# A change to a kernel

A Trainium2 kernel in Tile. Each change is traced through the code before it is run; then its result is given, and at the end why.

## The inputs

From the reference program:

~~~python
kernel_name = 'mk_gnn_preln_d2_gnn_r8_118a41'
~~~

The reference program's inputs, by name, type and shape:

~~~text
x: float32 [12500, 128]
src: int32 [200000]
dst: int32 [200000]
edge_attr_50: float32 [200000, 50]
L0_gnn_W_rel: float32 [128, 128]
L0_gnn_W_root: float32 [128, 128]
L0_gnn_b_rel: float32 [128]
L1_gnn_We1: float32 [50, 128]
L1_gnn_be1: float32 [128]
L1_gnn_We2: float32 [128, 128]
L1_gnn_be2: float32 [128]
L1_gnn_Wn1: float32 [128, 128]
L1_gnn_bn1: float32 [128]
L1_gnn_Wn2: float32 [128, 128]
L1_gnn_bn2: float32 [128]
~~~

## The kernel

This version passes the check below. Parts that the changes do not touch are left out, as marked.

~~~python
import math
from contextlib import ExitStack
import concourse.bass as bass
import concourse.tile as tile
from concourse import mybir
from concourse.bass import ds
from concourse.masks import make_identity
from concourse._compat import with_exitstack
F32 = mybir.dt.float32
I32 = mybir.dt.int32
AF = mybir.ActivationFunctionType
ALU = mybir.AluOpType
AX = mybir.AxisListType
PSUM = bass.MemoryType.PSUM
DRAM = bass.MemoryType.DRAM
P = 128
D = 128
GT = 8
GE = GT * P
W = 128
WG = 512
GL = 4
NB = 4
HB = 6
OB = 3
EG = 2
XB = 4
FB = 4
EP = 51
EPS = 1e-5
def batches_of(n_nodes):
    batches = []
    n0 = 0
    while n0 < n_nodes:
        nt = min(NB, (n_nodes - n0) // P)
        rows = P if nt else n_nodes - n0
        nt = max(nt, 1)
        batches.append((n0, rows, nt))
        n0 += rows * nt
    return batches
def last_groups(n_nodes, n_edges):
    ng = -(-n_edges // GE)
    groups = []
    for end in range(NB * P, n_nodes + NB * P, NB * P):
        share = min(end / n_nodes, 1.0)
        edges = share * n_edges + 5 * math.sqrt(n_edges * share * (1 - share)) + 16
        groups.append(min(ng - 1, -(-math.ceil(edges) // GE) - 1))
    return groups
def starts_needed(n_nodes, n_edges):
    ng = -(-n_edges // GE)
    need = [0] * ng
    for b, e in enumerate(last_groups(n_nodes, n_edges)):
        for g in range(e + 1, ng):
            need[g] = min((b + 1) * NB * P, n_nodes)
    return need
@with_exitstack
def kernel_body(
    ctx: ExitStack,
    tc: tile.TileContext,
    n_edges: int,
    x: bass.AP,
    src_t: bass.AP,
    dst_t: bass.AP,
    ef_t: bass.AP,
    need: bass.AP,
    w_rel_t: bass.AP,
    w_root_t: bass.AP,
    b_rel: bass.AP,
    we1: bass.AP,
    be1: bass.AP,
    we2: bass.AP,
    be2: bass.AP,
    wn1: bass.AP,
    bn1: bass.AP,
    wn2: bass.AP,
    bn2: bass.AP,
    out: bass.AP,
):
    nc = tc.nc
    N = x.shape[0]
    EF = we1.shape[0]
    assert EF <= EP == ef_t.shape[0]
    NT = src_t.shape[1]
    NG = NT // GT
    NW = -(-N // WG)
    assert NG <= 512 and N + W <= NW * WG
    ready = last_groups(N, n_edges)
    NBT = len(ready)
    batches = [(b * NB * P, min(NB, -(-(N - b * NB * P) // P))) for b in range(NBT)]
    FG = min(NG, NBT + FB)
    def rows_of(ap, n0, rows, nt):
        return ap[n0 : n0 + rows * nt, :].rearrange("(t p) d -> p t d", p=rows)
    def all_rows(t, rows, nt):
        return t.unsqueeze(1).to_broadcast([P, NB, D])[:rows, :nt, :]
    const = ctx.enter_context(tc.tile_pool(name="const", bufs=1))
    dram = ctx.enter_context(tc.tile_pool(name="dram", bufs=1, space=DRAM))
    def single(shape, name, dtype=F32):
        return const.tile(shape, dtype, name=name)
    h0_d = dram.tile([N, D], F32, name="h0_d")
    h1_d = dram.tile([N, D], F32, name="h1_d")
    agg = single([P, NW * WG], "agg")
    keep = single([P, -(-N // P), D], "keep")
    src_sb = single([P, NT], "src_sb", I32)
    rel = single([P, NG, GT], "rel")
    base_i = single([1, NG], "base_i", I32)
    bad_i = single([1, 1], "bad_i", I32)
    w_root_sb, w_rel_sb = single([D, D], "w_root_sb"), single([D, D], "w_rel_sb")
    we1_sb, we2_sb = single([EF, D], "we1_sb"), single([D, D], "we2_sb")
    wn1_sb, wn2_sb = single([D, D], "wn1_sb"), single([D, D], "wn2_sb")
    be1_sb, bn1_sb = single([D, 1], "be1_sb"), single([D, 1], "bn1_sb")
    be2_sb = single([P, D], "be2_sb")
    b_rel_r, bn2_r = single([1, NB, D], "b_rel_r"), single([1, NB, D], "bn2_r")
    ident, iota = single([P, P], "ident"), single([P, WG], "iota")
    eps, ones_c, ones_r = single([P, 1], "eps"), single([P, 1], "ones_c"), single([1, P], "ones_r")
    zero = single([P, 1], "zero")
    with (
        tc.tile_pool(name="fast", bufs=1) as fp,
        tc.tile_pool(name="fast_ps", bufs=1, space=PSUM) as pp,
    ):
        def many(n, shape, name, dtype=F32):
            return [fp.tile(shape, dtype, name=f"{name}{i}") for i in range(n)]
        base_f, need_f, count = (many(1, [1, NG], n)[0] for n in ("base_f", "need_f", "count"))
        inside_n, = many(1, [P, 1], "inside_n")
        total, = many(1, [1, 2], "total")
        hs = many(HB, [P, GT, D], "hs")
        oh = many(OB, [P, GT, W], "oh")
        ef = many(2, [P, EG * GE], "ef")
        dst_i = ef[1][:, :NT].bitcast(I32).rearrange("p (g t) -> p g t", t=GT)
        hid = many(2, [P, GT * P], "hid")
        st, mv = many(2, [P, NB, 6], "st"), many(2, [P, NB, 2], "mv")
        sd, rs, nm = many(2, [P, NB], "sd"), many(2, [P, NB], "rs"), many(2, [P, NB], "nm")
        stn, mvn = many(3, [P, NB, 6], "stn"), many(3, [P, NB, 2], "mvn")
        sdn, rsn, nmn = (many(3, [P, NB], n) for n in ("sdn", "rsn", "nmn"))
        xt = many(XB, [P, NB, D], "xt")
        hT = many(1, [P, NB, P], "hT")
        h0 = many(3, [P, NB, D], "h0")
        h1 = h0[:2]
        hid2 = many(1, [P, NB * P], "hid2")
        ot = xt[:3]
        assert NT <= EG * GE
        io_b, ap0, ap1, b3 = (pp.tile([P, WG], F32, name=f"bank{i}") for i in range(4))
        hp_b, wp_b = (pp.tile([P, 2 * WG], F32, name=f"pair{i}") for i in range(2))
        io, ap = io_b[:, :W], [ap0[:, :W], ap1[:, :W]]
        op = b3.rearrange("p (t d) -> p t d", d=D)
        wp = wp_b.rearrange("p (t d) -> p t d", d=D)
        tp = wp_b[:, :WG].rearrange("p (t d) -> p t d", d=P)
        rp = wp_b[:, WG:].rearrange("p (t d) -> p t d", d=D)
        b4 = hp_b[:, :WG]
        AB = len(ap)
        V, A, T, G, S = nc.vector, nc.scalar, nc.tensor, nc.gpsimd, nc.sync
        sems, counts, seen, done = {}, {}, {}, {}
        def inc(ins, sem, by=1):
            if sem not in sems:
                sems[sem], counts[sem] = tc.alloc_semaphore(f"s_{sem}"), 0
            ins.then_inc(sems[sem], by)
            counts[sem] += by
            return sem, counts[sem]
        def at(engine, *needs):
            best = {}
            for need_ in needs:
                if need_ is not None:
                    best[need_[0]] = max(best.get(need_[0], 0), need_[1])
            for sem, n in best.items():
                if n > seen.get((engine.engine, sem), 0):
                    seen[engine.engine, sem] = n
                    engine.wait_ge(sems[sem], n)
        tiles_of = [min(GT, -(-(n_edges - g * GE) // P)) for g in range(NG)]
        def fetch(layer, g):
            k = layer * NG + g
            at(G, done["src", 0 if g < 8 else 1], done.get(("ap", k - HB)))
            if layer:
                at(G, *(done["h1 out", b] for b in range(max(0, NBT - 2), NBT)))
            elif g >= FG:
                at(G, *(done["h0 out", b] for b in range(max(0, NBT - 3), NBT)))
            for t in range(tiles_of[g]):
                ins = G.indirect_dma_start(
                    out=hs[k % HB][:, t, :], out_offset=None,
                    in_=h1_d if layer else x if g < FG else h0_d,
                    in_offset=bass.IndirectOffsetOnAxis(
                        ap=src_sb[:, g * GT + t : g * GT + t + 1], axis=0
                    ),
                )
                done["hs", k] = inc(ins, f"hs{k % HB}", 16)
        def compare(layer, g):
            n = tiles_of[g]
            k = layer * NG + g
            at(V, done.get(("ap", k - OB)), done["rel"])
            return V.tensor_tensor(
                oh[k % OB][:, :n, :],
                io.unsqueeze(1).to_broadcast([P, n, W]),
                rel[:, g, :n].unsqueeze(2).to_broadcast([P, n, W]),
                ALU.is_equal,
            )
        def stats(xr, n, rows, st_, mv_, sd_, free):
            at(V, *free)
            for t in range(n):
                ins = V.bn_stats(st_[:rows, t, :], xr[:rows, t, :])
            at(V, inc(ins, "dve"))
            for t in range(n):
                ins = V.bn_aggr(mv_[:rows, t, :], st_[:rows, t, :])
            at(A, inc(ins, "dve"))
            ins = A.activation(sd_[:rows, :n], mv_[:rows, :n, 1], AF.Sqrt, bias=eps[:rows])
            return inc(ins, "act")
        def scales(n, rows, mv_, sd_, rs_, nm_, deviations):
            at(V, deviations)
            ins = V.reciprocal(rs_[:rows, :n], sd_[:rows, :n])
            at(V, inc(ins, "dve"))
            ins = V.scalar_tensor_tensor(
                nm_[:rows, :n], mv_[:rows, :n, 0], -1.0, rs_[:rows, :n], op0=ALU.mult, op1=ALU.mult
            )
            return inc(ins, "dve")
        def normalized(h, xr, n, rows, rs_, nm_):
            for t in range(n):
                ins = A.activation(
                    h[:rows, t, :], xr[:rows, t, :], AF.Relu,
                    bias=nm_[:rows, t : t + 1], scale=rs_[:rows, t : t + 1],
                )
            return inc(ins, "act")
        pending, later, clock = [], [], [0]
        def push(unit):
            clock[0] += 1
            unit[0]()
            while pending:
                pending.pop()()
            pending.append(unit[1])
            while later and later[0][0] <= clock[0]:
                later.pop(0)[1]()
        def norm(g, c):
            n = min(NB, tiles_of[g] - c * NB)
            xr = hs[g % HB][:, c * NB : (c + 1) * NB, :]
            dev = []
            def first():
                dev.append(stats(xr, n, P, st[c], mv[c], sd[c], (done["hs", g], done.get(("h", c)))))
            def second():
                at(A, scales(n, P, mv[c], sd[c], rs[c], nm[c], *dev))
                done["h", c] = done["h of", g] = normalized(xr, xr, n, P, rs[c], nm[c])
            return first, second
        def load(g):
            n = min(EG, NG - g)
            e = ef[g // EG % 2]
            at(S, done.get(("hp", g - EG - 1)), done["inside"])
            ins = S.dma_start(out=e[:EP, : n * GE], in_=ef_t[:, g * GE : (g + n) * GE])
            done["ef", g // EG] = inc(ins, f"ef{g // EG % 2}", 16)
        def hidden(g):
            n = tiles_of[g] * P
            at(T, done["ef", g // EG], done.get(("hid", g - 1)), done["const"])
            e = ef[g // EG % 2][:EF, g % EG * GE : (g % EG + 1) * GE]
            for c in range(0, n, WG):
                m = min(WG, n - c)
                ins = T.matmul(hp_b[:, c : c + m], we1_sb, e[:, c : c + m], start=True, stop=True)
            done["hp", g] = inc(ins, "pe")
            at(A, done["hp", g], done.get(("wp", g - 2)))
            ins = A.activation(hid[g % 2][:, :n], hp_b[:, :n], AF.Silu, bias=be1_sb)
            done["hid", g] = inc(ins, "act")
        def weigh(g):
            n = tiles_of[g]
            at(T, done["hid", g], done.get(("msg", g - 1)), done["keep", NBT - 1])
            for t in range(n):
                ins = T.matmul(
                    wp[:, t, :], hid[g % 2][:, t * P : (t + 1) * P], we2_sb, start=True, stop=True
                )
            done["wp", g] = inc(ins, "pe")
            compare(1, g)
            at(V, done["wp", g])
            w, h = wp[:, :n, :], hs[(NG + g) % HB][:, :n, :]
            ins = V.tensor_add(w, w, be2_sb.unsqueeze(1).to_broadcast([P, n, D]))
            at(V, inc(ins, "dve"), done["hs", NG + g])
            done["msg", g] = inc(V.tensor_mul(h, w, h), "dve")
        def scatter(layer, g):
            k = layer * NG + g
            if layer:
                at(T, done["msg", g])
            else:
                at(T, done["h of", g] if g < FG else done["hs", k], done["oh", k])
            at(T, done.get(("add", k - AB)))
            for t in range(tiles_of[g]):
                ins = T.matmul(
                    ap[k % AB], hs[k % HB][:, t, :], oh[k % OB][:, t, :],
                    start=(t == 0), stop=(t == tiles_of[g] - 1),
                )
            done["ap", k] = inc(ins, "pe")
        firsts = {}
        def add(layer, g):
            k = layer * NG + g
            if g % GL == 0:
                _, firsts[k] = nc.values_load_multi_w_load_instructions(
                    base_i[0:1, g : min(g + GL, NG)],
                    engines=[mybir.EngineType.DVE], min_val=0, max_val=N - 1,
                )
            at(V, done["ap", k], done.get(("add", k - 1)), done["agg"])
            window = agg[:, ds(firsts[k - g % GL][g % GL], W)]
            done["add", k] = inc(V.tensor_add(window, window, ap[k % AB]), "dve")
            return done["add", k]
        def node_dma(b, sb, dram_, sem, load, second=None):
            n0, nt = batches[b]
            whole = min(nt, (N - n0) // P)
            if whole:
                parts = [(S, sb[:, :whole, :], rows_of(dram_, n0, P, whole))]
            else:
                parts = []
            if whole < nt:
                left = N - n0 - whole * P
                parts.append((second or S, sb[:left, whole, :], dram_[n0 + whole * P : N, :]))
            for engine, chip, memory in parts:
                o, i = (chip, memory) if load else (memory, chip)
                last = inc(engine.dma_start(out=o, in_=i), sem, 16)
            return last
        def node_load(b):
            at(S, done.get(("kept", b - XB)))
            done["xt", b] = node_dma(b, xt[b % XB], x, f"xt{b % XB}", True)
        def node_root(b):
            n0, nt = batches[b]
            xr, h, i = xt[b % XB], h0[b % 3], b % 2
            dev = []
            def first():
                dev.append(
                    stats(xr, nt, P, stn[i], mvn[i], sdn[i], (done["xt", b], done.get(("h0", b - 2))))
                )
            def second():
                at(A, scales(nt, P, mvn[i], sdn[i], rsn[i], nmn[i], *dev))
                at(A, done.get(("h0 out", b - 3)), done.get(("tp", b - 3)))
                done["h0", b] = normalized(h, xr, nt, P, rsn[i], nmn[i])
                at(S, done["h0", b])
                done["h0 out", b] = node_dma(b, h, h0_d, f"h0out{b % 3}", False)
                at(T, done["h0", b], done.get(("hT", b - 1)), done["ident"])
                for t in range(nt):
                    ins = T.transpose(tp[:, t, :], h[:, t, :], ident)
                done["tp", b] = inc(ins, "pe")
                later.append((clock[0] + 2, lambda: node_root_b(b)))
            return first, second
        def node_root_b(b):
            n0, nt = batches[b]
            at(A, done["tp", b], done.get(("rp", b - 1)))
            done["hT", b] = inc(A.copy(hT[0][:, :nt, :], tp[:, :nt, :]), "act")
            later.append((clock[0] + 1, lambda: node_root_c(b)))
        def node_root_c(b):
            n0, nt = batches[b]
            at(T, done["hT", b], done.get(("kept", b - 1)), done["const"])
            for t in range(nt):
                ins = T.matmul(rp[:, t, :], hT[0][:, t, :], w_root_sb, start=True, stop=True)
            done["rp", b] = inc(ins, "pe")
            later.append((clock[0] + 2, lambda: node_root_d(b)))
        def node_root_d(b):
            n0, nt = batches[b]
            t0 = n0 // P
            at(V, done["rp", b])
            ins = V.tensor_add(keep[:, t0 : t0 + nt, :], rp[:, :nt, :], xt[b % XB][:, :nt, :])
            done["kept", b] = inc(ins, "dve")
            if b + XB < NBT:
                node_load(b + XB)
        def node_sum(b):
            n0, nt = batches[b]
            t0 = n0 // P
            at(T, done.get(("keep", b - 1)), done["const"], done["ones"])
            T.matmul(op[:, :nt, :], ones_r, b_rel_r[:, :nt, :], start=True, stop=False)
            at(T, done["add", ready[b]])
            for t in range(nt):
                s = n0 + t * P
                ins = T.matmul(
                    op[:, t, :], agg[:, s : s + P], w_rel_sb, start=False, stop=(t == nt - 1)
                )
            done["op", b] = inc(ins, "pe")
            at(V, done["op", b], done["kept", b])
            o = op[:, :nt, :]
            ins = V.tensor_add(o, o, keep[:, t0 : t0 + nt, :])
            done["dev", b] = stats(
                op, nt, P, stn[2], mvn[2], sdn[2], (inc(ins, "dve"), done.get(("h1", b - 1)))
            )
            ins = V.memset(agg[:, n0 : n0 + nt * P], 0.0)
            done["agg"] = inc(ins, "dve")
        def node_norm(b):
            n0, nt = batches[b]
            at(A, scales(nt, P, mvn[2], sdn[2], rsn[2], nmn[2], done["dev", b]))
            if b < 2:
                at(A, *(done["h0 out", b] for b in range(max(0, NBT - 3), NBT)))
            else:
                at(A, done["h1 out", b - 2], done["keep", b - 2])
            done["h1", b] = normalized(h1[b % 2], op, nt, P, rsn[2], nmn[2])
        def node_store(b):
            at(S, done["h1", b])
            if b == NBT - 1:
                at(A, done["h1", b])
            done["h1 out", b] = node_dma(b, h1[b % 2], h1_d, f"h1out{b % 2}", False, A)
        def node_keep(b):
            n0, nt = batches[b]
            t0 = n0 // P
            at(V, done["h1", b])
            ins = V.tensor_add(keep[:, t0 : t0 + nt, :], op[:, :nt, :], h1[b % 2][:, :nt, :])
            done["keep", b] = inc(ins, "dve")
        def node_hidden(b):
            n0, nt = batches[b]
            m = nt * P
            at(T, done["add", NG + ready[b]], done.get(("ot", b - 1)), done["keep", NBT - 1])
            ins = T.matmul(b3[:, :m], wn1_sb, agg[:, n0 : n0 + m], start=True, stop=True)
            at(A, inc(ins, "pe"), done.get(("out mm", b - 1)))
            ins = A.activation(hid2[0][:, :m], b3[:, :m], AF.Silu, bias=bn1_sb)
            done["hid2", b] = inc(ins, "act")
        def node_out(b):
            n0, nt = batches[b]
            t0 = n0 // P
            at(T, done["hid2", b])
            T.matmul(op[:, :nt, :], ones_r, bn2_r[:, :nt, :], start=True, stop=False)
            for t in range(nt):
                ins = T.matmul(
                    op[:, t, :], hid2[0][:, t * P : (t + 1) * P], wn2_sb,
                    start=False, stop=(t == nt - 1),
                )
            done["out mm", b] = inc(ins, "pe")
            at(V, done["out mm", b], done.get(("out", b - 3)))
            o = ot[b % 3][:, :nt, :]
            ins = V.tensor_add(o, op[:, :nt, :], keep[:, t0 : t0 + nt, :])
            done["ot", b] = inc(ins, "dve")
        def node_out_store(b):
            at(S, done["ot", b])
            if b == NBT - 1:
                at(A, done["ot", b])
            done["out", b] = node_dma(b, ot[b % 3], out, f"out{b % 3}", False, A)
        with tc.tile_critical():
            first = min(8, NG) * GT
            done["src", 0] = inc(S.dma_start(out=src_sb[:, :first], in_=src_t[:, :first]), "src0", 16)
            ins = S.dma_start(out=dst_i, in_=dst_t.rearrange("p (g t) -> p g t", t=GT))
            done["dst"] = inc(ins, "dst", 16)
            if first < NT:
                ins = S.dma_start(out=src_sb[:, first:], in_=src_t[:, first:])
            done["src", 1] = inc(ins, "src1", 16) if first < NT else done["src", 0]
            for b in range(min(XB, NBT)):
                node_load(b)
            done["need"] = inc(S.dma_start(out=need_f, in_=need), "need", 16)
            for t, ap_ in (
                (w_root_sb, w_root_t), (b_rel_r, b_rel.unsqueeze(1).to_broadcast([1, NB, D])),
                (w_rel_sb, w_rel_t), (we1_sb, we1), (we2_sb, we2),
                (wn1_sb, wn1), (wn2_sb, wn2), (be1_sb, be1), (bn1_sb, bn1),
                (be2_sb, be2.to_broadcast([P, D])),
                (bn2_r, bn2.unsqueeze(1).to_broadcast([1, NB, D])),
            ):
                done["const"] = inc(S.dma_start(out=t, in_=ap_), "const", 16)
            ins = G.iota(
                iota, pattern=[[1, WG]], base=0, channel_multiplier=0,
                allow_small_or_imprecise_dtypes=True,
            )
            done["iota"] = inc(ins, "pool")
# ... lines 442 to 478 left out
            def check_b():
                at(V, done["inside"])
                ins = V.tensor_scalar(total[:, 0:1], b4[0:1, :1], -1.0, float(n_edges), op0=ALU.mult, op1=ALU.add)
                at(V, inc(ins, "dve"))
                ins = V.tensor_add(total[:, 0:1], total[:, 0:1], total[:, 1:2])
                at(V, inc(ins, "dve"))
                done["checked"] = inc(V.tensor_copy(bad_i, total[:, 0:1]), "dve")
            beside = {0: {}, 1: {}}
            def plan(layer, g, what):
                beside[layer].setdefault(min(max(g, 0), NG), []).append(what)
            for layer, parts in (
                (0, (node_sum, node_norm, node_keep, node_store)),
                (1, (node_hidden, node_out, node_out_store)),
            ):
                begin = 0 if layer else FG
                for b in range(NBT):
                    begin = max(begin, ready[b] + 1)
                    for i, part in enumerate(parts):
                        plan(layer, begin + i, lambda b=b, part=part: part(b))
                    begin += len(parts) - 1
            plan(0, FG, check_a)
            plan(0, FG + 1, check_b)
            for g in range(0, min(2 * EG, NG), EG):
                plan(0, max(NG - 8, FG + 2), lambda g=g: load(g))
            for g in range(min(2, NG)):
                plan(0, max(NG - 7, FG + 2), lambda g=g: hidden(g))
            nothing = (lambda: None, lambda: None)
            for layer in range(2):
                fetch(layer, 0)
                if layer:
                    weigh(0)
                else:
                    done["oh", 0] = inc(compare(0, 0), "dve")
                for g in range(NG):
                    k = layer * NG + g
                    if g + 1 < NG:
                        fetch(layer, g + 1)
                    if not layer:
                        if g + 1 < NG:
                            compared = compare(0, g + 1)
                            if not g:
                                done["oh", 1] = inc(compared, "dve")
                        if g < FG:
                            for c in range(-(-tiles_of[g] // NB)):
                                push(norm(g, c))
                            push(node_root(g) if g < NBT else nothing)
                        if g:
                            done["oh", k + 1] = add(0, g - 1)
                        scatter(0, g)
                    else:
                        if g:
                            add(1, g - 1)
                        if 2 * EG <= g + 3 < NG and (g + 3) % EG == 0:
                            load(g + 3)
                        if g + 2 < NG:
                            hidden(g + 2)
                        scatter(1, g)
                        if g + 1 < NG:
                            weigh(g + 1)
                    for what in beside[layer].get(g, ()):
                        what()
                add(layer, NG - 1)
                for what in beside[layer].get(NG, ()):
                    what()
            G.drain()
            for b in range(max(0, NBT - 3), NBT):
                at(S, done["out", b])
    with (
        tc.tile_pool(name="slow", bufs=1) as sp,
        tc.tile_pool(name="slow_ps", bufs=1, space=PSUM) as pp,
    ):
        def norm_relu(xt, rows, nt):
            st = sp.tile([P, NB, 6], F32, name="st")
            mv = sp.tile([P, NB, 2], F32, name="mv")
            for t in range(nt):
                nc.vector.bn_stats(st[:rows, t, :], xt[:rows, t, :])
                nc.vector.bn_aggr(mv[:rows, t, :], st[:rows, t, :])
            sd = sp.tile([P, NB], F32, name="sd")
            nc.scalar.activation(sd[:rows, :nt], mv[:rows, :nt, 1], AF.Sqrt, bias=eps[:rows])
            rs = sp.tile([P, NB], F32, name="rs")
            nc.vector.reciprocal(rs[:rows, :nt], sd[:rows, :nt])
            nm = sp.tile([P, NB], F32, name="nm")
# ... lines 561 to 563 left out
            h = sp.tile([P, NB, D], F32, name="h")
# ... lines 565 to 570 left out
        def all_edges(h_d, weighted):
            nc.vector.memset(agg, 0.0)
            with tc.For_i(0, NG, 1) as g:
                idx = sp.tile([P, GT], I32, name="idx")
                nc.sync.dma_start(out=idx, in_=src_t[:, ds(g * GT, GT)])
                to_i = sp.tile([P, GT], I32, name="to_i")
                nc.sync.dma_start(out=to_i, in_=dst_t[:, ds(g * GT, GT)])
                to = sp.tile([P, GT], F32, name="to")
                nc.vector.tensor_copy(to, to_i)
                hs = sp.tile([P, GT, D], F32, name="hs")
# ... lines 581 to 585 left out
                if weighted:
                    ef = sp.tile([EF, GE], F32, name="ef")
                    nc.sync.dma_start(out=ef, in_=ef_t[:EF, ds(g * GE, GE)])
                    for c in range(0, GT, NB):
                        hp = pp.tile([P, NB * P], F32, name="hp")
# ... lines 591 to 593 left out
                        hid = sp.tile([P, NB * P], F32, name="hid")
                        nc.scalar.activation(hid, hp, AF.Silu, bias=be1_sb)
                        wp = pp.tile([P, NB, D], F32, name="wp")
# ... lines 597 to 601 left out
                        msg = sp.tile([P, NB, D], F32, name="msg")
                        nc.vector.tensor_add(msg, wp, all_rows(be2_sb, P, NB))
                        nc.vector.tensor_mul(hs[:, c : c + NB, :], msg, hs[:, c : c + NB, :])
                for w in range(NW):
                    off = sp.tile([P, GT], F32, name="off")
                    nc.vector.tensor_scalar_add(off, to, float(-w * WG))
                    oh = sp.tile([P, GT, WG], F32, name="oh")
# ... lines 609 to 614 left out
                    ap = pp.tile([P, WG], F32, name="ap")
# ... lines 616 to 622 left out
        with tc.If(bad > 0):
            for n0, rows, nt in batches_of(N):
                xt = sp.tile([P, NB, D], F32, name="xt")
# ... lines 626 to 628 left out
                tp = pp.tile([P, NB, P], F32, name="tp")
                for t in range(nt):
                    nc.tensor.transpose(tp[:, t, :rows], h[:rows, t, :], ident[:rows, :rows])
                hT = sp.tile([P, NB, P], F32, name="hT")
                nc.scalar.copy(hT[:, :nt, :rows], tp[:, :nt, :rows])
                rp = pp.tile([P, NB, D], F32, name="rp")
# ... lines 635 to 645 left out
            for n0, rows, nt in batches_of(N):
                op = pp.tile([P, NB, D], F32, name="op")
# ... lines 648 to 658 left out
            for n0, rows, nt in batches_of(N):
                m = rows * nt
                hp = pp.tile([P, NB * P], F32, name="hp")
                nc.tensor.matmul(hp[:, :m], wn1_sb, agg[:, n0 : n0 + m], start=True, stop=True)
                hid = sp.tile([P, NB * P], F32, name="hid")
                nc.scalar.activation(hid[:, :m], hp[:, :m], AF.Silu, bias=bn1_sb)
                op = pp.tile([P, NB, D], F32, name="op")
# ... lines 666 to 673 left out
                ot = sp.tile([P, NB, D], F32, name="ot")
                nc.vector.tensor_add(
                    ot[:rows, :nt, :], op[:rows, :nt, :], keep[:rows, n0 // P : n0 // P + nt, :]
                )
                nc.sync.dma_start(out=rows_of(out, n0, rows, nt), in_=ot[:rows, :nt, :])
def kernel(**inputs):
    import numpy as np
    import concourse.bacc as bacc
    from concourse.bass_utils import run_bass_kernel_spmd
    a = {k: np.asarray(v) for k, v in inputs.items()}
    n_edges = a["src"].shape[0]
    pad = -n_edges % GE
    def by_tile(v, fill):
        return np.pad(v, (0, pad), constant_values=fill).reshape(-1, P).T
    arrays = {
        "x": a["x"],
        "src_t": by_tile(a["src"], 0),
        "dst_t": by_tile(a["dst"], -1),
        "ef_t": np.pad(a["edge_attr_50"].T, ((0, EP - a["edge_attr_50"].shape[1]), (0, pad))),
        "need": np.array([starts_needed(a["x"].shape[0], n_edges)], np.float32),
        "w_rel_t": a["L0_gnn_W_rel"].T,
        "w_root_t": a["L0_gnn_W_root"].T,
        "b_rel": a["L0_gnn_b_rel"].reshape(1, -1),
        "we1": a["L1_gnn_We1"],
# ... lines 698 to 707 left out
    args = [
        nc.dram_tensor(k, v.shape, mybir.dt.from_np(v.dtype), kind="ExternalInput").ap()
        for k, v in arrays.items()
    ]
    args.append(nc.dram_tensor("out_x", a["x"].shape, F32, kind="ExternalOutput").ap())
# ... lines 713 to 717 left out
~~~

## The check

Each version is built for the chip and then run in the instruction-level simulator with its race detector on. The run must end, and the outputs must be finite and agree with the reference within bounds. A version can fail by a data race, a semaphore race, a deadlock, NaN or inf, wrong values, a read of memory that it has not written, or a refusal by the build. The simulator fills memory that was never written with NaN and refuses most reads of bytes that still belong to an earlier tile. Tile gives a tile its slot at its first write; tiles of one tag take their slots in the order in which the code first writes them, while other ready work may be reordered; a deadlock over slots is found when the kernel is built.

## Change 1, to the kernel above

~~~diff
--- before.py
+++ after.py
@@ -27,6 +27,9 @@
 XB = 4
 FB = 4
 EP = 51
+HELP = (2, 3)
+HC = (72, 64)
+HL = 16
 EPS = 1e-5
 def batches_of(n_nodes):
     batches = []
@@ -46,6 +49,13 @@
         edges = share * n_edges + 5 * math.sqrt(n_edges * share * (1 - share)) + 16
         groups.append(min(ng - 1, -(-math.ceil(edges) // GE) - 1))
     return groups
+def helped(n_nodes, n_edges):
+    ng = n_edges // GE
+    nbt = len(last_groups(n_nodes, n_edges))
+    return [
+        list(range(begin + 5 + step, ng - 1, step))
+        for begin, step in ((min(ng, nbt + FB), HELP[0]), (nbt + 1, HELP[1]))
+    ]
 def starts_needed(n_nodes, n_edges):
     ng = -(-n_edges // GE)
     need = [0] * ng
@@ -63,6 +73,7 @@
     dst_t: bass.AP,
     ef_t: bass.AP,
     need: bass.AP,
+    help_t: bass.AP,
     w_rel_t: bass.AP,
     w_root_t: bass.AP,
     b_rel: bass.AP,
@@ -88,6 +99,7 @@
     NBT = len(ready)
     batches = [(b * NB * P, min(NB, -(-(N - b * NB * P) // P))) for b in range(NBT)]
     FG = min(NG, NBT + FB)
+    helps = [(layer, h) for layer, groups in enumerate(helped(N, n_edges)) for h in groups]
     def rows_of(ap, n0, rows, nt):
         return ap[n0 : n0 + rows * nt, :].rearrange("(t p) d -> p t d", p=rows)
     def all_rows(t, rows, nt):
@@ -98,8 +110,10 @@
         return const.tile(shape, dtype, name=name)
     h0_d = dram.tile([N, D], F32, name="h0_d")
     h1_d = dram.tile([N, D], F32, name="h1_d")
+    keep_d = dram.tile([N, D], F32, name="keep_d")
     agg = single([P, NW * WG], "agg")
-    keep = single([P, -(-N // P), D], "keep")
+    table = single([P, -(-N // P) * P], "table")
+    keep = table.rearrange("p (t d) -> p t d", d=D)
     src_sb = single([P, NT], "src_sb", I32)
     rel = single([P, NG, GT], "rel")
     base_i = single([1, NG], "base_i", I32)
@@ -132,19 +146,18 @@
         stn, mvn = many(3, [P, NB, 6], "stn"), many(3, [P, NB, 2], "mvn")
         sdn, rsn, nmn = (many(3, [P, NB], n) for n in ("sdn", "rsn", "nmn"))
         xt = many(XB, [P, NB, D], "xt")
-        hT = many(1, [P, NB, P], "hT")
+        hc = many(2, [P, P], "hc")
+        help_i, = many(1, list(help_t.shape), "help_i", I32)
         h0 = many(3, [P, NB, D], "h0")
         h1 = h0[:2]
         hid2 = many(1, [P, NB * P], "hid2")
-        ot = xt[:3]
         assert NT <= EG * GE
         io_b, ap0, ap1, b3 = (pp.tile([P, WG], F32, name=f"bank{i}") for i in range(4))
         hp_b, wp_b = (pp.tile([P, 2 * WG], F32, name=f"pair{i}") for i in range(2))
         io, ap = io_b[:, :W], [ap0[:, :W], ap1[:, :W]]
         op = b3.rearrange("p (t d) -> p t d", d=D)
         wp = wp_b.rearrange("p (t d) -> p t d", d=D)
-        tp = wp_b[:, :WG].rearrange("p (t d) -> p t d", d=P)
-        rp = wp_b[:, WG:].rearrange("p (t d) -> p t d", d=D)
+        tp = [wp_b[:, c : c + WG].rearrange("p (t d) -> p t d", d=P) for c in (0, WG)]
         b4 = hp_b[:, :WG]
         AB = len(ap)
         V, A, T, G, S = nc.vector, nc.scalar, nc.tensor, nc.gpsimd, nc.sync
@@ -172,7 +185,7 @@
                 at(G, *(done["h1 out", b] for b in range(max(0, NBT - 2), NBT)))
             elif g >= FG:
                 at(G, *(done["h0 out", b] for b in range(max(0, NBT - 3), NBT)))
-            for t in range(tiles_of[g]):
+            for t in range(tiles_of[g] - ((layer, g) in helps)):
                 ins = G.indirect_dma_start(
                     out=hs[k % HB][:, t, :], out_offset=None,
                     in_=h1_d if layer else x if g < FG else h0_d,
@@ -255,6 +268,8 @@
         def weigh(g):
             n = tiles_of[g]
             at(T, done["hid", g], done.get(("msg", g - 1)), done["keep", NBT - 1])
+            if not g:
+                at(T, *(done.get(("hx", k)) for k in range(NG)))
             for t in range(n):
                 ins = T.matmul(
                     wp[:, t, :], hid[g % 2][:, t * P : (t + 1) * P], we2_sb, start=True, stop=True
@@ -264,14 +279,14 @@
             at(V, done["wp", g])
             w, h = wp[:, :n, :], hs[(NG + g) % HB][:, :n, :]
             ins = V.tensor_add(w, w, be2_sb.unsqueeze(1).to_broadcast([P, n, D]))
-            at(V, inc(ins, "dve"), done["hs", NG + g])
+            at(V, inc(ins, "dve"), done["hs", NG + g], done.get(("hx", NG + g)))
             done["msg", g] = inc(V.tensor_mul(h, w, h), "dve")
         def scatter(layer, g):
             k = layer * NG + g
             if layer:
                 at(T, done["msg", g])
             else:
-                at(T, done["h of", g] if g < FG else done["hs", k], done["oh", k])
+                at(T, done["h of", g] if g < FG else done["hs", k], done["oh", k], done.get(("hx", k)))
             at(T, done.get(("add", k - AB)))
             for t in range(tiles_of[g]):
                 ins = T.matmul(
@@ -286,6 +301,7 @@
                 _, firsts[k] = nc.values_load_multi_w_load_instructions(
                     base_i[0:1, g : min(g + GL, NG)],
                     engines=[mybir.EngineType.DVE], min_val=0, max_val=N - 1,
+                    skip_runtime_bounds_check_because="targets are nodes",
                 )
             at(V, done["ap", k], done.get(("add", k - 1)), done["agg"])
             window = agg[:, ds(firsts[k - g % GL][g % GL], W)]
@@ -305,10 +321,10 @@
                 o, i = (chip, memory) if load else (memory, chip)
                 last = inc(engine.dma_start(out=o, in_=i), sem, 16)
             return last
-        def node_load(b):
-            at(S, done.get(("kept", b - XB)))
-            done["xt", b] = node_dma(b, xt[b % XB], x, f"xt{b % XB}", True)
-        def node_root(b):
+        def node_load(b, dram_=x):
+            at(S, done.get(("xt free", b % XB)))
+            done["xt", b] = node_dma(b, xt[b % XB], dram_, f"xt{b % XB}", True)
+        def node_first(b):
             n0, nt = batches[b]
             xr, h, i = xt[b % XB], h0[b % 3], b % 2
             dev = []
@@ -318,51 +334,40 @@
                 )
             def second():
                 at(A, scales(nt, P, mvn[i], sdn[i], rsn[i], nmn[i], *dev))
-                at(A, done.get(("h0 out", b - 3)), done.get(("tp", b - 3)))
-                done["h0", b] = normalized(h, xr, nt, P, rsn[i], nmn[i])
+                at(A, done.get(("h0 out", b - 3)), done.get(("turned", b - 3)))
+                done["h0", b] = done["xt free", b % XB] = normalized(h, xr, nt, P, rsn[i], nmn[i])
                 at(S, done["h0", b])
                 done["h0 out", b] = node_dma(b, h, h0_d, f"h0out{b % 3}", False)
-                at(T, done["h0", b], done.get(("hT", b - 1)), done["ident"])
+                if b + XB < NBT:
+                    node_load(b + XB)
+                at(T, done["h0", b], done.get(("table", b - 2)), done["ident"])
                 for t in range(nt):
-                    ins = T.transpose(tp[:, t, :], h[:, t, :], ident)
-                done["tp", b] = inc(ins, "pe")
-                later.append((clock[0] + 2, lambda: node_root_b(b)))
+                    ins = T.transpose(tp[i][:, t, :], h[:, t, :], ident)
+                done["turned", b] = inc(ins, "pe")
+                later.append((clock[0] + 2, lambda: node_table(b, tp[i])))
             return first, second
-        def node_root_b(b):
-            n0, nt = batches[b]
-            at(A, done["tp", b], done.get(("rp", b - 1)))
-            done["hT", b] = inc(A.copy(hT[0][:, :nt, :], tp[:, :nt, :]), "act")
-            later.append((clock[0] + 1, lambda: node_root_c(b)))
-        def node_root_c(b):
-            n0, nt = batches[b]
-            at(T, done["hT", b], done.get(("kept", b - 1)), done["const"])
-            for t in range(nt):
-                ins = T.matmul(rp[:, t, :], hT[0][:, t, :], w_root_sb, start=True, stop=True)
-            done["rp", b] = inc(ins, "pe")
-            later.append((clock[0] + 2, lambda: node_root_d(b)))
-        def node_root_d(b):
-            n0, nt = batches[b]
-            t0 = n0 // P
-            at(V, done["rp", b])
-            ins = V.tensor_add(keep[:, t0 : t0 + nt, :], rp[:, :nt, :], xt[b % XB][:, :nt, :])
-            done["kept", b] = inc(ins, "dve")
-            if b + XB < NBT:
-                node_load(b + XB)
+        def node_table(b, turned):
+            n0, nt = batches[b]
+            m = nt * P
+            at(A, done["turned", b])
+            ins = A.copy(table[:, n0 : n0 + m], turned.rearrange("p t d -> p (t d)")[:, :m])
+            done["table", b] = inc(ins, "act")
         def node_sum(b):
             n0, nt = batches[b]
-            t0 = n0 // P
-            at(T, done.get(("keep", b - 1)), done["const"], done["ones"])
+            at(T, done.get(("keep", b - 1)), done["const"], done["ones"], done["table", b])
             T.matmul(op[:, :nt, :], ones_r, b_rel_r[:, :nt, :], start=True, stop=False)
-            at(T, done["add", ready[b]])
-            for t in range(nt):
-                s = n0 + t * P
-                ins = T.matmul(
-                    op[:, t, :], agg[:, s : s + P], w_rel_sb, start=False, stop=(t == nt - 1)
-                )
+            for layer_agg, w_sb in ((table, w_root_sb), (agg, w_rel_sb)):
+                for t in range(nt):
+                    s = n0 + t * P
+                    ins = T.matmul(
+                        op[:, t, :], layer_agg[:, s : s + P], w_sb,
+                        start=False, stop=(layer_agg is agg and t == nt - 1),
+                    )
+                at(T, done["add", ready[b]])
             done["op", b] = inc(ins, "pe")
-            at(V, done["op", b], done["kept", b])
+            at(V, done["op", b], done["xt", b])
             o = op[:, :nt, :]
-            ins = V.tensor_add(o, o, keep[:, t0 : t0 + nt, :])
+            ins = V.tensor_add(o, o, xt[b % XB][:, :nt, :])
             done["dev", b] = stats(
                 op, nt, P, stn[2], mvn[2], sdn[2], (inc(ins, "dve"), done.get(("h1", b - 1)))
             )
@@ -376,29 +381,49 @@
             else:
                 at(A, done["h1 out", b - 2], done["keep", b - 2])
             done["h1", b] = normalized(h1[b % 2], op, nt, P, rsn[2], nmn[2])
+        def node_keep(b):
+            n0, nt = batches[b]
+            at(V, done["h1", b])
+            ins = V.tensor_add(xt[b % XB][:, :nt, :], op[:, :nt, :], h1[b % 2][:, :nt, :])
+            done["keep", b] = done["b3"] = inc(ins, "dve")
         def node_store(b):
             at(S, done["h1", b])
             if b == NBT - 1:
                 at(A, done["h1", b])
             done["h1 out", b] = node_dma(b, h1[b % 2], h1_d, f"h1out{b % 2}", False, A)
-        def node_keep(b):
-            n0, nt = batches[b]
-            t0 = n0 // P
-            at(V, done["h1", b])
-            ins = V.tensor_add(keep[:, t0 : t0 + nt, :], op[:, :nt, :], h1[b % 2][:, :nt, :])
-            done["keep", b] = inc(ins, "dve")
+            at(S, done["keep", b])
+            kept = node_dma(b, xt[b % XB], keep_d, f"kept{b % XB}", False)
+            done["kept", b] = done["xt free", b % XB] = kept
+            if b + XB < NBT:
+                node_load(b + XB)
+        def node_again(b):
+            i = b % 3
+            at(S, done["h1 out", b], done.get(("turned again", b - 3)))
+            if b < 3:
+                at(S, *(done["h1 out", c] for c in range(max(0, NBT - 2), NBT)))
+            done["h1 in", b] = node_dma(b, h0[i], h1_d, f"h1in{i}", True)
+        def node_turn(b):
+            n0, nt = batches[b]
+            at(T, done["h1 in", b], done["b3"])
+            for t in range(nt):
+                ins = T.transpose(op[:, t, :], h0[b % 3][:, t, :], ident)
+            done["turned", b] = done["turned again", b] = inc(ins, "pe")
+            at(A, done["op", NBT - 1], *done.get("columns", ()))
+            node_table(b, op)
+            done["b3"] = done["table", b]
         def node_hidden(b):
             n0, nt = batches[b]
             m = nt * P
-            at(T, done["add", NG + ready[b]], done.get(("ot", b - 1)), done["keep", NBT - 1])
+            at(T, done["add", NG + ready[b]], done["b3"], done["keep", NBT - 1])
             ins = T.matmul(b3[:, :m], wn1_sb, agg[:, n0 : n0 + m], start=True, stop=True)
             at(A, inc(ins, "pe"), done.get(("out mm", b - 1)))
             ins = A.activation(hid2[0][:, :m], b3[:, :m], AF.Silu, bias=bn1_sb)
-            done["hid2", b] = inc(ins, "act")
+            done["hid2", b] = done["b3"] = inc(ins, "act")
+            if b + 2 < NBT:
+                node_load(b + 2, keep_d)
         def node_out(b):
             n0, nt = batches[b]
-            t0 = n0 // P
-            at(T, done["hid2", b])
+            at(T, done["hid2", b], done["b3"])
             T.matmul(op[:, :nt, :], ones_r, bn2_r[:, :nt, :], start=True, stop=False)
             for t in range(nt):
                 ins = T.matmul(
@@ -406,15 +431,54 @@
                     start=False, stop=(t == nt - 1),
                 )
             done["out mm", b] = inc(ins, "pe")
-            at(V, done["out mm", b], done.get(("out", b - 3)))
-            o = ot[b % 3][:, :nt, :]
-            ins = V.tensor_add(o, op[:, :nt, :], keep[:, t0 : t0 + nt, :])
-            done["ot", b] = inc(ins, "dve")
+            at(V, done["out mm", b], done["xt", b])
+            o = xt[b % XB][:, :nt, :]
+            ins = V.tensor_add(o, op[:, :nt, :], o)
+            done["ot", b] = done["b3"] = inc(ins, "dve")
         def node_out_store(b):
             at(S, done["ot", b])
             if b == NBT - 1:
                 at(A, done["ot", b])
-            done["out", b] = node_dma(b, ot[b % 3], out, f"out{b % 3}", False, A)
+            out_done = node_dma(b, xt[b % XB], out, f"out{b % XB}", False, A)
+            done["out", b] = done["xt free", b % XB] = out_done
+        def copies(i, lo, hi, engine, kind):
+            for c in range(lo, hi, HL):
+                n = min(HL, hi - c)
+                at(engine, done["help"])
+                _, nodes = nc.values_load_multi_w_load_instructions(
+                    help_i[i % P : i % P + 1, i // P, c : c + n], engines=[kind],
+                    min_val=0, max_val=N - 1, skip_runtime_bounds_check_because="sources are nodes",
+                )
+                at(engine, done.get(("tile", i - 2)), *(done["table", b] for b in range(NBT)))
+                for j in range(n):
+                    to, column = hc[i % 2][:, c + j : c + j + 1], table[:, ds(nodes[j], 1)]
+                    if engine is V:
+                        ins = V.tensor_add(to, column, io[:, 0:1])
+                    else:
+                        ins = A.copy(to, column)
+            return inc(ins, "dve" if engine is V else "act")
+        def spread(i, layer, part):
+            step, cut = HELP[layer], HC[layer]
+            for engine, kind, first, last in (
+                (V, mybir.EngineType.DVE, 0, cut), (A, mybir.EngineType.Activation, cut, P)
+            ):
+                lo, hi = (first + (last - first) * (part + j) // step // 8 * 8 for j in (0, 1))
+                if part + 1 == step:
+                    hi = last
+                done["columns", engine is V] = copies(i, lo, hi, engine, kind)
+            done["columns"] = done["columns", True], done["columns", False]
+        def turn(i, layer):
+            bank = b3[:, :P] if layer else tp[i % 2][:, 0, :]
+            at(T, *done["columns"])
+            at(T, done["b3"] if layer else done.get(("placed", i - 2)), done["table", NBT - 1])
+            done["tile", i] = inc(T.transpose(bank, hc[i % 2], ident), "pe")
+        def place(i, layer, h):
+            bank = b3[:, :P] if layer else tp[i % 2][:, 0, :]
+            k = layer * NG + h
+            at(A, done["tile", i], done.get(("ap", k - HB)))
+            done["hx", k] = done["placed", i] = inc(A.copy(hs[k % HB][:, GT - 1, :], bank), "act")
+            if layer:
+                done["b3"] = done["placed", i]
         with tc.tile_critical():
             first = min(8, NG) * GT
             done["src", 0] = inc(S.dma_start(out=src_sb[:, :first], in_=src_t[:, :first]), "src0", 16)
@@ -426,6 +490,7 @@
             for b in range(min(XB, NBT)):
                 node_load(b)
             done["need"] = inc(S.dma_start(out=need_f, in_=need), "need", 16)
+            done["help"] = inc(S.dma_start(out=help_i, in_=help_t), "help", 16)
             for t, ap_ in (
                 (w_root_sb, w_root_t), (b_rel_r, b_rel.unsqueeze(1).to_broadcast([1, NB, D])),
                 (w_rel_sb, w_rel_t), (we1_sb, we1), (we2_sb, we2),
@@ -496,6 +561,19 @@
                     for i, part in enumerate(parts):
                         plan(layer, begin + i, lambda b=b, part=part: part(b))
                     begin += len(parts) - 1
+            for b in range(min(XB, NBT)):
+                plan(0, NBT + 1, lambda b=b: node_load(b))
+            for b in range(NBT):
+                plan(1, b - 1, lambda b=b: node_again(b))
+                plan(1, b, lambda b=b: node_turn(b))
+            for b in range(min(2, NBT)):
+                plan(1, ready[0] - 1, lambda b=b: node_load(b, keep_d))
+            for i, (layer, h) in enumerate(helps):
+                step = HELP[layer]
+                for part in range(step):
+                    plan(layer, h - 4 - step + part, lambda *a, i=i, layer=layer, part=part: spread(i, layer, part))
+                plan(layer, h - 4, lambda i=i, layer=layer: turn(i, layer))
+                plan(layer, h - 2, lambda i=i, layer=layer, h=h: place(i, layer, h))
             plan(0, FG, check_a)
             plan(0, FG + 1, check_b)
             for g in range(0, min(2 * EG, NG), EG):
@@ -521,7 +599,7 @@
                         if g < FG:
                             for c in range(-(-tiles_of[g] // NB)):
                                 push(norm(g, c))
-                            push(node_root(g) if g < NBT else nothing)
+                            push(node_first(g) if g < NBT else nothing)
                         if g:
                             done["oh", k + 1] = add(0, g - 1)
                         scatter(0, g)
@@ -541,7 +619,7 @@
                 for what in beside[layer].get(NG, ()):
                     what()
             G.drain()
-            for b in range(max(0, NBT - 3), NBT):
+            for b in range(max(0, NBT - XB), NBT):
                 at(S, done["out", b])
     with (
         tc.tile_pool(name="slow", bufs=1) as sp,
@@ -685,12 +763,17 @@
     pad = -n_edges % GE
     def by_tile(v, fill):
         return np.pad(v, (0, pad), constant_values=fill).reshape(-1, P).T
+    helps = [h for groups in helped(a["x"].shape[0], n_edges) for h in groups]
+    help_t = np.zeros((P, -(-max(len(helps), 1) // P), P), np.int32)
+    for i, h in enumerate(helps):
+        help_t[i % P, i // P] = a["src"][(h + 1) * GE - P : (h + 1) * GE]
     arrays = {
         "x": a["x"],
         "src_t": by_tile(a["src"], 0),
         "dst_t": by_tile(a["dst"], -1),
         "ef_t": np.pad(a["edge_attr_50"].T, ((0, EP - a["edge_attr_50"].shape[1]), (0, pad))),
         "need": np.array([starts_needed(a["x"].shape[0], n_edges)], np.float32),
+        "help_t": help_t,
         "w_rel_t": a["L0_gnn_W_rel"].T,
         "w_root_t": a["L0_gnn_W_root"].T,
         "b_rel": a["L0_gnn_b_rel"].reshape(1, -1),
~~~

### Trace

1. The hunks in order.
- Constants `HELP`, `HC`, `HL`, and `helped`, which lists groups per layer.
- New input `help_t`; new DRAM tensor `keep_d`; `table` takes the bytes of `keep`.
- `hT` and `ot` go; `hc` (two [P, P]) and `help_i` come; `tp` becomes the two banks of `wp_b`.
- `fetch` drops the last tile of a helped group; `weigh`, `scatter` wait on `hx`.
- `add` skips the runtime bounds check.
- `node_load` waits on `xt free`; `node_first`/`node_table` replace the root chain; `node_sum` multiplies from `table` and adds `xt`.
- `node_keep` writes `xt`; `node_store` also stores to `keep_d`; `node_again`/`node_turn` rebuild `table` from `h1_d` through `b3`.
- `node_hidden`, `node_out` and others pass `done["b3"]` along.
- `copies`, `spread`, `turn`, `place` gather 128 columns of `table`, transpose them and write tile 7 of `hs`.
- The plan and host side add these.

2. `table` and `keep` have the same size per partition when D = P = 128. Removing `hT` frees 2 KiB, `hc` takes 1 KiB and `help_i` a small amount. `help_t` has shape [P, ceil(helps/P), P], and `help_i[i % P, i // P, c:c+n]` matches the host's fill. Space does not tighten.

3. Does the floor in `spread` lose columns? Layer 0: V has 72 columns, parts 0..32 and 32..72; A has 56, giving 72..96 and 96..128. Layer 1: V 0..16, 16..40, 40..64; A likewise up to 128 by `hi = last`. All columns are written. `V.tensor_add(to, column, io[:, 0:1])` has one SBUF and one PSUM input, legal for VectorE, and adds the first iota value, 0 if the unseen setup copies the iota there.

4. Is `hc` reused safely? `copies` waits on `tile` i-2 and on every `table`; `turn` waits on both last column copies. Each engine's semaphore is cumulative, so earlier parts are included.

5. Do the x reloads see free slots? At g = NBT the last `second` has run, and the planned loads stand at NBT+1. `xt free` is then the last `normalized` on A of each slot, itself behind the V statistics. Later batches reload in `node_store(b)` after `kept`. `node_sum` waits on `done["xt", b]`.

6. Does `node_load(b, keep_d)` read rows before they are stored? Batches congruent modulo 4 share semaphore `kept{b % XB}`, and `xt free` holds the total for the slot, so the wait includes batch b. After that S has already seen it. `node_hidden(b)` loads b+2, whose slot was freed by `out` b-2, issued at or before the beat of hidden b-1.

7. Does `node_again` overwrite `h0`/`h1` early? For b < 3 it waits on the last two `h1 out`; S has also waited on every `keep` in `node_store`. `h0 out` was waited on by A before the first h1. The third slot's old readers lie behind those. Ordered.

8. Is `table` still being read when `node_turn` rewrites it? A waits on `done["op", NBT-1]` and the last layer-0 `columns`. Layer-1 spreads begin at h-7 ≥ NBT+2, after node_turn NBT-1 at beat NBT-1. Covered. The slow path's alias `keep` is partly in unseen lines; nothing is claimed there.

9. In layer 0 `turn` uses `tp[i % 2]`, two separate banks, waiting on `placed` i-2 and the last `table`. `weigh(0)` waits on all layer-0 `hx` before rewriting `wp_b`. `place` waits on `ap` k-6, recorded at g = h-6. `fetch` leaves tile 7 untouched, and scatter waits on `hx`. This half is sound.

10. In layer 1 the bank for `turn` is `b3[:, :P]`, shared with `op`, `node_hidden` and `node_out`. Who holds the bank between the transpose and the copy? `turn` at beat h-4 writes it and records only `done["tile", i]`. `place` at h-2 reads it and only then sets `done["b3"] = done["placed", i]`. For these two beats `b3` still names an older event, so another T writer gets no wait on the pending copy.

11. Do node parts fall into that gap? Helped h are NBT+9, NBT+12, NBT+15 and on to NG-3. Turn beats are NBT+5, NBT+8, ...; place beats NBT+7, NBT+10, .... Within one beat node parts come first, as they are planned first. So the gap covers two of every three beats, h-3 and h-2. `node_hidden` stands at `begin`, `node_out` at `begin + 1`. Two consecutive beats cannot both avoid a gap two long in a period of three. Any batch whose pair lies between NBT+5 and about NG-4 collides. `ready` spreads the batches over all of NG (share of edges), so with helped groups present, middle batches land there. The exact beats are not worked out here.

12. Case hidden at h-4, out at h-3. `turn` follows hidden and waits on hid2. Then `node_out` waits on `hid2` and `done["b3"]`, both hid2, and writes the whole bank with `T.matmul(op..., start=True)`. `place` on A waits on `done["tile", i]`, an earlier PE count. A's read of `b3[:, :P]` is not ordered with the matmuls that overwrite it: a same-bank access by two engines, which the Trainium skill's PSUM page calls a collision.

13. Case hidden at h-3, out at h-2. The hidden matmul destroys the tile. A's silu waits for that matmul, then `node_out` writes after hid2 while `place`, waiting only on the older tile count, reads: again unordered. Case hidden at h-2, out at h-1: A's silu precedes the copy, and out waits on `placed`; here the copy reads hidden products, ordered but wrong messages.

14. Is there another wait that orders `place`? Its second need, `("ap", k - HB)`, is scatter of group h-6, earlier on T. It does not cover node_out. `hid2` is on A itself. Nothing closes it.

15. `node_turn` interleaved with hidden and out is safe, since it hands `b3` on at once and `node_out` waits on it; the hole is only in `turn`/`place`.

16. Weighing: the forecast is a failure in layer 1, where `b3` is rewritten by node_hidden/node_out while a helped tile waits there. Two of three alignments give an unordered PE write against an ACT read, which the race detector should report before the final comparison; wrong values are the second possibility. A pass would require that no node pair falls in the helped range, unlikely with many batches.

Verdict before the run: it fails with a data race (chance of passing: 8 in 100).

### Result

The version failed with a data race.

~~~text
PsumBankConflict: PSUM bank conflict (core 0): Activation READ(bank3_149) and the earlier DVE READ(bank3_149) both use PSUM bank 3, partitions 0-31, and nothing orders them: the earlier instruction is DVE instruction #7533 and engine Activation is only synchronized with DVE instructions through #7512.
Prior Instruction I-45864 : DVE TensorTensor wait:S[s_xt3]>=208 out=[dt.float32@xt3_138_set:[[512, 128], [1, 512]]] in=[dt.float32@bank3_149_set:[[512, 128], [1, 512]], dt.float32@xt3_138_set:[[512, 128], [1, 512]]] op=AluOpType.add  update:S[s_dve]++1
Current Instruction I-46071 : ACT TensorCopy out=[dt.float32@hs5_102_set+896:[[1024, 128], [1, 128]]] in=[dt.float32@bank3_149_set:[[512, 128], [1, 128]]]  update:S[s_act]++1
~~~

## Trying a fix

Steps 10 to 13 found this hole in `b3`. The message names another access through it: I-46071 is the layer-1 `place` copy into `hs5` tile 7 (+896), and DVE #7533, beyond the synchronized #7512, is the `node_out` add into `xt3`.

~~~diff
--- before.py
+++ after.py
@@ -574,5 +574,5 @@
                     plan(layer, h - 4 - step + part, lambda *a, i=i, layer=layer, part=part: spread(i, layer, part))
                 plan(layer, h - 4, lambda i=i, layer=layer: turn(i, layer))
-                plan(layer, h - 2, lambda i=i, layer=layer, h=h: place(i, layer, h))
+                plan(layer, h - 4 if layer else h - 2, lambda i=i, layer=layer, h=h: place(i, layer, h))
             plan(0, FG, check_a)
             plan(0, FG + 1, check_b)
~~~

In layer 1 `place` now directly follows `turn`, so no node part can take `b3` before `done["b3"]` names the copy. `("ap", k - HB)` is recorded at beat h-6, and `hx` still precedes `weigh(h)`. Layer 0 keeps its separate banks. No space or count changes. The remaining risk is a second fault later in layer 1, in the reloads of `xt` or the final outputs, that the early stop hid. Chance of passing: 83 in 100.

The patched version passed the check.

The run confirms that the bank conflict is gone and that no second fault stood behind it in the simulator; the patched version was not run on a chip. The patch cures the fault: the tile leaves `b3` before a node part can reuse the bank. It gives up the two beats between transpose and copy in layer 1. Layer 0 needs no such change, since its tiles have separate banks and wait on `placed`.

## Why change 1 failed

The deciding rule is the one on the Trainium skill's PSUM page: two engines on one bank and quadrant collide, and a ScalarE read against a VectorE read counts. Before the change only node parts used `b3` in layer 1: `node_hidden` waited on the `ot` of the batch before and `node_out` on `hid2`, and each part issues both the write and the read of its products, so nothing unread lay in the bank from one beat to the next. On a chip two such reads that overlap raise an error and mostly return wrong data; whether or not they overlap, the copy takes output products in place of the tile (not run).

The trace in hindsight. The forecast was right. Step 10 decided it: `done["b3"]` names an older event while the tile waits in `b3`.

Step 12 is false in "not ordered with the matmuls that overwrite it". With out at h-3, the loop's `hidden(g + 2)` at beat h-2 makes A wait on a later PE count, and the same page says that MATMULs complete in program order. The matmuls are ordered and the tile is lost; the open pair is the DVE add against `place`, the kind that the message names. Step 14's "Nothing closes it" is false likewise for that PE pair. Step 16's "Two of three alignments give an unordered PE write" recounts to one, hidden at h-3 with out at h-2.

The result settles step 11's doubt: a pair does land in the gap. The patched version passed with only the beat of `place` in layer 1 changed.

To carry over. When a shared PSUM bank is guarded by one "last user" record, check that the drain is issued, and that the record names it, before the next user of the bank is issued. A record that named only the fill would not do: the next matmul follows the fill on the same engine and would still overwrite the tile. Check every access by another engine to the same bank and quadrant against the drain, reads included.
